# Neighbour-list scratch laid over the group-key buffer, and a small Pool memset placed after each gather descriptor

A Trainium2 kernel in raw Bass, reviewed for correctness before it was run.

## The reference

~~~python
import numpy as np
import jax
import jax.numpy as jnp
def _softmax(x, axis=-1):
    return jax.nn.softmax(x, axis=axis)
def _gelu(x):
    return jax.nn.gelu(x, approximate=True)
def _silu(x):
    return jax.nn.silu(x)
def _sigmoid(x):
    return jax.nn.sigmoid(x)
def _layernorm(x, axis=-1, eps=1e-05):
    m = jnp.mean(x, axis=axis, keepdims=True)
    v = jnp.var(x, axis=axis, keepdims=True)
    return (x - m) / jnp.sqrt(v + eps)
def _scatter_add(tgt, idx, src, axis=0):
    return tgt.at[idx].add(src)
def _segment_sum(src, seg, n):
    return jax.ops.segment_sum(src, seg, n)
kernel_name = 'mk_adj_resnorm_d4_adj_r2_6f4469'
def setup_inputs(seed: int=0):
    np.random.seed(seed)
    _w = jnp.asarray
    def _rec_inputs():
        import jax
        import jax.numpy as jnp
        _gk = jax.random.key(seed)
        x = -0.0005146 + 1 * jax.random.normal(jax.random.fold_in(_gk, 1), (8, 1024, 128), jnp.float32)
        _a = jax.random.bernoulli(jax.random.fold_in(_gk, 2), 0.015625, (8, 1024, 1024))
        adj = _a.astype(jnp.int32)
        return (x, adj)
    x, adj = _rec_inputs()
    def _L0_gnn_setup():
        import jax, jax.numpy as jnp
        import numpy as np
        B, N, C, OUT, S = (4, 1024, 128, 128, 25)
        DENSITY = 0.008
        key = jax.random.key(seed)
        kA, kX, kW = jax.random.split(key, 3)
        A = jax.random.bernoulli(kA, DENSITY, (B, N, N)).astype(jnp.int32)
        X = jax.random.normal(kX, (B, N, C), dtype=jnp.float32)
        W = jax.random.normal(kW, (2 * C, OUT), dtype=jnp.float32) * np.float32(1.0 / np.sqrt(2 * C))
        b = jnp.zeros((OUT,), dtype=jnp.float32)
        return {'A': A, 'X': X, 'W': W, 'b': b}
    _L0_gnn_all = _L0_gnn_setup()
    _L0_gnn_in = {k: v for k, v in _L0_gnn_all.items() if k in ('W', 'b')}
    del _L0_gnn_all
    def _L1_gnn_setup():
        import jax, jax.numpy as jnp
        import numpy as np
        ALPHA = 0.2
        SCALE_ATT = 1.0
        NEG_MASK = -9000000000000000.0
        key = jax.random.key(seed)
        k1, k2, k3, k4 = jax.random.split(key, 4)
        B, N, Din, Dout = (32, 512, 128, 128)
        h = jax.random.normal(k1, (B, N, Din), dtype=jnp.float32)
        adj = jax.random.randint(k2, (B, N, N), 0, 2, dtype=jnp.int32)
        W = jax.random.normal(k3, (Dout, Din), dtype=jnp.float32) * (1.0 / np.sqrt(Din))
        b = jnp.zeros((Dout,), dtype=jnp.float32)
        a = jax.random.normal(k4, (2 * Dout,), dtype=jnp.float32) * 0.1
        return {'h': h, 'adj': adj, 'W': W, 'b': b, 'a': a}
    _L1_gnn_all = _L1_gnn_setup()
    _L1_gnn_in = {k: v for k, v in _L1_gnn_all.items() if k in ('W', 'b', 'a')}
    del _L1_gnn_all
    def _L2_gnn_setup():
        import jax, jax.numpy as jnp
        import numpy as np
        ALPHA = 0.2
        NEG_BIG = -9000000000000000.0
        key = jax.random.key(seed)
        k1, k2, k3, k4 = jax.random.split(key, 4)
        B, N, Fin, Fout = (16, 512, 128, 128)
        h = jax.random.normal(k1, (B, N, Fin), dtype=jnp.float32)
        adj = jax.random.randint(k2, (B, N, N), 0, 2, dtype=jnp.int32)
        def xavier(k, shape, gain=1.414):
            fan_in, fan_out = (shape[0], shape[1])
            bound = gain * np.sqrt(6.0 / (fan_in + fan_out))
            return jax.random.uniform(k, shape, jnp.float32, -bound, bound)
        W = xavier(k3, (Fin, Fout))
        a = xavier(k4, (2 * Fout, 1))
        return {'h': h, 'adj': adj, 'W': W, 'a': a}
    _L2_gnn_all = _L2_gnn_setup()
    _L2_gnn_in = {k: v for k, v in _L2_gnn_all.items() if k in ('W', 'a')}
    del _L2_gnn_all
    def _L3_gnn_setup():
        import jax, jax.numpy as jnp
        import numpy as np
        B, N, H = (64, 512, 128)
        NEG = -1000.0
        key = jax.random.key(seed)
        k = jax.random.split(key, 6)
        s = 1.0 / np.sqrt(H).astype(np.float32)
        return {'inputs': jax.random.normal(k[0], (B, N, H), dtype=jnp.float32), 'dep_adjs': jax.random.randint(k[1], (B, N, N), 0, 2, dtype=jnp.int32), 'att_W': jax.random.normal(k[2], (H, H), dtype=jnp.float32) * s, 'W0': jax.random.normal(k[3], (H, H), dtype=jnp.float32) * s, 'b0': jnp.zeros((H,), dtype=jnp.float32), 'W1': jax.random.normal(k[4], (H, H), dtype=jnp.float32) * s, 'b1': jnp.zeros((H,), dtype=jnp.float32)}
    _L3_gnn_all = _L3_gnn_setup()
    _L3_gnn_in = {k: v for k, v in _L3_gnn_all.items() if k in ('att_W', 'W0', 'b0', 'W1', 'b1')}
    del _L3_gnn_all
    return {'x': x, 'adj': adj, 'L0_gnn_W': _L0_gnn_in['W'], 'L0_gnn_b': _L0_gnn_in['b'], 'L1_gnn_W': _L1_gnn_in['W'], 'L1_gnn_b': _L1_gnn_in['b'], 'L1_gnn_a': _L1_gnn_in['a'], 'L2_gnn_W': _L2_gnn_in['W'], 'L2_gnn_a': _L2_gnn_in['a'], 'L3_gnn_att_W': _L3_gnn_in['att_W'], 'L3_gnn_W0': _L3_gnn_in['W0'], 'L3_gnn_b0': _L3_gnn_in['b0'], 'L3_gnn_W1': _L3_gnn_in['W1'], 'L3_gnn_b1': _L3_gnn_in['b1']}
def reference(x, adj, L0_gnn_W, L0_gnn_b, L1_gnn_W, L1_gnn_b, L1_gnn_a, L2_gnn_W, L2_gnn_a, L3_gnn_att_W, L3_gnn_W0, L3_gnn_b0, L3_gnn_W1, L3_gnn_b1):
    import jax
    import jax.numpy as jnp
    def _L0_gnn_ref(A, X, W, b):
        import jax, jax.numpy as jnp
        import numpy as np
        B, N, C, OUT, S = (4, 1024, 128, 128, 25)
        DENSITY = 0.008
        mask = A != 0
        neg_inf = jnp.float32(-jnp.inf)
        pri = -jnp.arange(N, dtype=jnp.float32)
        scores = jnp.where(mask, pri, neg_inf)
        vals, idx = jax.lax.top_k(scores, S)
        valid = vals > neg_inf
        feats = jax.vmap(lambda x, i: x[i])(X, idx)
        feats = jnp.where(valid[..., None], feats, neg_inf)
        agg = feats.max(axis=2)
        degree = mask.sum(axis=-1)
        agg = jnp.where((degree <= S)[..., None], jnp.maximum(agg, 0.0), agg)
        h = jnp.concatenate([X, agg], axis=-1)
        out = jax.nn.relu(jnp.einsum('bnf,fo->bno', h, W) + b)
        return out
    def _L1_gnn_ref(h, adj, W, b, a):
        import jax, jax.numpy as jnp
        import numpy as np
        ALPHA = 0.2
        SCALE_ATT = 1.0
        NEG_MASK = -9000000000000000.0
        z = jnp.einsum('bnd,od->bno', h, W) + b
        Dout = z.shape[-1]
        a1, a2 = (a[:Dout], a[Dout:])
        s1 = jnp.einsum('bnd,d->bn', z, a1)
        s2 = jnp.einsum('bnd,d->bn', z, a2)
        e = jax.nn.leaky_relu(s1[:, :, None] + s2[:, None, :], negative_slope=ALPHA)
        e = jnp.where(adj > 0, e, NEG_MASK) * SCALE_ATT
        attention = jax.nn.softmax(e, axis=-1)
        h_prime = jnp.einsum('bij,bjd->bid', attention, z)
        return jax.nn.elu(h_prime)
    def _L2_gnn_ref(h, adj, W, a):
        import jax, jax.numpy as jnp
        import numpy as np
        ALPHA = 0.2
        NEG_BIG = -9000000000000000.0
        Fout = W.shape[1]
        Wh = jnp.einsum('bnf,fo->bno', h, W)
        a1, a2 = (a[:Fout, 0], a[Fout:, 0])
        f1 = Wh @ a1
        f2 = Wh @ a2
        e = jax.nn.leaky_relu(f1[:, :, None] + f2[:, None, :], negative_slope=ALPHA)
        attention = jnp.where(adj > 0, e, jnp.float32(NEG_BIG))
        attention = jax.nn.softmax(attention, axis=2)
        h_prime = jnp.einsum('bij,bjo->bio', attention, Wh)
        return jax.nn.elu(h_prime)
    def _L3_gnn_ref(inputs, dep_adjs, att_W, W0, b0, W1, b1):
        import jax, jax.numpy as jnp
        import numpy as np
        B, N, H = (64, 512, 128)
        NEG = -1000.0
        mask = jnp.where(dep_adjs == 1, 0.0, NEG).astype(inputs.dtype)
        q = jnp.einsum('bnh,hk->bnk', inputs, att_W)
        score = jnp.einsum('bnk,bmk->bnm', q, inputs) / jnp.sqrt(jnp.asarray(H, inputs.dtype))
        att_adjs = jax.nn.softmax(score + mask, axis=-1)
        x = inputs
        for W, b in ((W0, b0), (W1, b1)):
            xw = jnp.einsum('bnh,hk->bnk', x, W) + b
            x = jnp.tanh(jnp.einsum('bnm,bmk->bnk', att_adjs, xw))
        return x
    x = _layernorm(x + _L0_gnn_ref(adj, x, L0_gnn_W, L0_gnn_b), axis=-1)
    x = _layernorm(x + _L1_gnn_ref(x, adj, L1_gnn_W, L1_gnn_b, L1_gnn_a), axis=-1)
    x = _layernorm(x + _L2_gnn_ref(x, adj, L2_gnn_W, L2_gnn_a), axis=-1)
    x = _layernorm(x + _L3_gnn_ref(x, adj, L3_gnn_att_W, L3_gnn_W0, L3_gnn_b0, L3_gnn_W1, L3_gnn_b1), axis=-1)
    return x
_drawn_inputs = setup_inputs
def setup_inputs(seed=0):
    import zlib
    import numpy as np
    out = dict(_drawn_inputs(seed))
    spreads = {'L0_gnn_b': (0.0, 0.1),
     'L1_gnn_b': (0.0, 0.1),
     'L3_gnn_b0': (0.0, 0.1),
     'L3_gnn_b1': (0.0, 0.1)}
    factors = {}
    for name, (base, spread) in spreads.items():
        noise = np.random.default_rng([zlib.crc32(name.encode()), seed]).standard_normal(out[name].shape)
        drawn = base * np.exp(spread * noise) if base else spread * noise
        out[name] = jnp.asarray(drawn.astype(out[name].dtype))
    for name, factor in factors.items():
        out[name] = (out[name] * factor).astype(out[name].dtype)
    return out
~~~

## The kernel before

This version passed the check below.

Parts that the change does not touch are left out, as marked.

~~~python
import concourse.bass as bass
from concourse import mybir
from contextlib import ExitStack
F32 = mybir.dt.float32
BF16 = mybir.dt.bfloat16
F32R = mybir.dt.float32r
I32 = mybir.dt.int32
U32 = mybir.dt.uint32
ALU = mybir.AluOpType
ACT = mybir.ActivationFunctionType
AX = mybir.AxisListType
P = 128
SAMPLES = 25
NEG_SLOPE = 0.2
EPS = 1e-5
GROUP = 4
PARTS = 3
HALF = 4
RING = 3
LOWEST = -3.0e38
MASKED = 1000.0
GATHERED = 20
GATHERED_FIRST = 13
PICKED = SAMPLES - GATHERED
PICKED_FIRST = SAMPLES - GATHERED_FIRST
X_PARTS = 2
CHUNKS = 2
RSQRT_GUESS = float(0x5f3759df)
class Signal:
    def __init__(self, ctx, nc, name, per, unit=1, ahead=0, first=None):
        self.sem = ctx.enter_context(nc.semaphore(name))
        self.per, self.unit, self.ahead = per, unit, ahead
        self.extra = 0 if first is None else first - per
    def at(self, b, k):
        extra = 0 if isinstance(b, int) and b == 0 else self.extra
        return b * (self.per * self.unit) + (k + self.ahead + extra) * self.unit
    def raised_by(self, instruction):
        return instruction.then_inc(self.sem, self.unit)
class Steps:
    def __init__(self, eng):
        self.settle = eng.drain
    def done(self, instruction):
        pass
    def link(self, instruction):
        self.settle()
FIRST_TILES = 12
FIRST_POOL = {3: 0, 7: 1, 11: 2, 15: 3, 19: 4, 23: 5}
FIRST_LISTS = 16
FIRST_FEEDS = {13: 0, 17: 1}
ATTENTION_PICKS = {2: 4, 4: 5, 6: 6}
FEED_PLACE = {0: 0, 1: 1, 2: 2, 3: 7}
FEED = {0: (1, 2), 1: (1, 3), 2: (2, 0), 3: (2, 1)}
SIDE = {"layer 0": [("keys", 1, 1)],
        "gat 1": [("members", 1, 1)],
        "gat 1 heads": [("keys", 1, 2), ("pool", 1, 0)],
        "gat 2": [("members", 1, 2)],
        "gat 2 heads": [("keys", 1, 3), ("pool", 1, 1)],
        "attention": [("members", 1, 3), ("pool", 1, 2)],
        "steps": [("pool", 1, 3), ("keys", 2, 0), ("members", 2, 0), ("pool", 1, 4)],
        "last step": [("pool", 1, 5)],
        "end": [("pool", 1, 6), ("pool", 1, 7)]}
def gathered_slots(b):
    return GATHERED_FIRST if isinstance(b, int) and b == 0 else GATHERED
def picked_slots(b):
    return SAMPLES - gathered_slots(b)
def tops(b):
    return -(-gathered_slots(b) // 8) * 8
def ring_tiles(i, tiles):
    return len(range(i, tiles, RING))
def exists(b, ahead, graphs, in_loop):
    return in_loop or b + ahead < graphs
def build_graph_layers(nc, x, adj, w0, b0, w1, b1, a1, w2, a2, watt, w3a, b3a, w3b, b3b, out):
    B, N, C = x.shape
    T = N // P
    PAIRS = T // 2
    G = N // GROUP
    GP = P // GROUP
    LOOPED = B - 2
    TOP = tops(1)
    assert C == P and T == 2 * HALF and LOOPED % 2 == 0
    x_rows = x.rearrange("b n c -> (b n) c")
    x_tiles = x.rearrange("b (t p) c -> b p t c", p=P)
    out_tiles = out.rearrange("b (t p) c -> b p t c", p=P)
    adj_tiles = adj.rearrange("b (t p) m -> b t p m", p=P)
    with ExitStack() as ctx:
        def sb(name, shape, dt=F32):
            return ctx.enter_context(nc.sbuf_tensor(name, shape, dt))
        def ps(name, shape, dt=F32):
            return ctx.enter_context(nc.psum_tensor(name, shape, dt))
        def signal(name, per, unit=1, ahead=0, first=None):
            return Signal(ctx, nc, name, per, unit, ahead, first)
        ident = sb("ident", [P, P])
        ident_bf = sb("ident_bf", [P, P], BF16)
        ident_masked = sb("ident_masked", [P, P], BF16)
        minus_one = sb("minus_one", [P, 1])
        pack_w = sb("pack_w", [P, GP], BF16)
        group_key = sb("group_key", [P, G])
        w0_sb = sb("w0_sb", [P, 2, P])
        bias_parts = sb("bias_parts", [PARTS, 4, 1, P], BF16)
        ones_bf = sb("ones_bf", [PARTS, P], BF16)
        gat_w1 = sb("gat_w1", [P, P])
        gat_wt0 = sb("gat_wt0", [P, P])
        gat_a = [sb(f"gat_a{l}", [P, 2]) for l in range(2)]
        gat_srow = [sb(f"gat_srow{l}", [P, 2, P]) for l in range(2)]
        b1_row = sb("b1_row", [1, P])
        b1_col = sb("b1_col", [P, 1])
        score_bias = sb("score_bias", [P, 2])
        neg_score_bias = sb("neg_score_bias", [P, 2])
        watt_sb = sb("watt_sb", [P, P])
        w3_sb = [sb(f"w3_sb{l}", [P, P]) for l in range(2)]
        count_through = sb("count_through", [P, P], BF16)
        count_rest = sb("count_rest", [P, P], BF16)
        adj_in = sb("adj_in", [P, 2, N], I32)
        adj_bf = sb("adj_bf", [P, 2, N], BF16)
        adj_less_1 = sb("adj_less_1", [P, 2, N], BF16)
        adj_t = [sb(f"adj_t{i}", [P, T, N], BF16) for i in range(2)]
        degree = [sb(f"degree{i}", [P, T]) for i in range(2)]
        isolated = [sb(f"isolated{i}", [P, T]) for i in range(2)]
        connected = [sb(f"connected{i}", [P, T]) for i in range(2)]
        pool_floor = [sb(f"pool_floor{i}", [P, T]) for i in range(2)]
        keys = sb("keys", [P, 2, G])
        top_keys = sb("top_keys", [P, 2, TOP])
        top_int = sb("top_int", [P, 2, TOP], I32)
        top_base = sb("top_base", [P, 2, TOP], I32)
        top_bit = sb("top_bit", [P, GROUP, 2, TOP], I32)
        members = sb("members", [P, 2, GROUP, TOP])
        top_members = sb("top_members", [P, 2, TOP])
        missing = sb("missing", [P, 2, GATHERED])
        row_base = sb("row_base", [P, 1])
        row_f = sb("row_f", [P, 2, GATHERED])
        rows = sb("rows", [P, T, GATHERED], U32)
        gathered = sb("gathered", [P, RING, GATHERED * C])
        running = [sb(f"running{h}", [P, T, N // 2], BF16) for h in range(2)]
        hot = [sb(f"hot{c}", [P, T // CHUNKS, N // 2], F32R) for c in range(CHUNKS)]
        x_parts = [sb(f"x_part{i}", [P, T, C], F32R) for i in range(X_PARTS)]
        best_t = sb("best_t", [P, N])
        pooled = sb("pooled", [P, T, C])
        xs = [sb(f"xs{i}", [P, T, C]) for i in range(2)]
        xt = sb("xt", [P, N])
        row_gain = sb("row_gain", [P, N])
        queries = row_gain
        work = sb("work", [P, 3, N])
        relu_part = work[:, 0, :].rearrange("p (t c) -> p t c", t=T)
        exp_part = work[:, 1, :].rearrange("p (t c) -> p t c", t=T)
        probs_t = sb("probs_t", [P, T, N])
        pooled_t = probs_t[:, 0, :]
        bias_in = work[0:PARTS, 1, P:P + 4 * P].rearrange("p (b a c) -> p b a c", b=4, a=1)
        gat_w = [probs_t[:, 0, 0:P], gat_w1[:, :]]
        gat_wt = [gat_wt0[:, :], probs_t[:, 0, P:2 * P]]
        bias_rest = work[0:PARTS, 2, 0:4 * P].rearrange("p (b a c) -> p b a c", b=4, a=1)
        bias_part = work[0:PARTS, 2, 4 * P:6 * P].bitcast(BF16).rearrange("p (b a c) -> p b a c", b=4, a=1)
        gat_arep = [work[:, 0, l * 2 * P:(l + 1) * 2 * P].rearrange("p (h c) -> p h c", h=2) for l in range(2)]
        b1_rep = work[:, 1, 0:P]
        group_key_i = row_gain[:, 0:G].bitcast(I32)
        values = sb("values", [P, T, C + 1])
        head = xt[:, :].rearrange("p (t c) -> p t c", t=T)
        iso_row = work[0:1, 2, :]
        x_sum = sb("x_sum", [P, 2])
        value_sum = sb("value_sum", [1, C + 1])
        n_nodes = sb("n_nodes", [1, 1])
        top_score = sb("top_score", [P, 2])
        recip_diag = sb("recip_diag", [P, 2, P])
        neg_top = sb("neg_top", [P, 1])
        crest = sb("crest", [P, 1])
        row_shift = sb("row_shift", [P, 1])
        col_shift = sb("col_shift", [P, 1])
        col_gap = sb("col_gap", [P, T])
        col_gain = sb("col_gain", [P, T])
        recip = sb("recip", [P, T])
        neg_max = sb("neg_max", [P, T])
        row_sum = sb("row_sum", [P, T])
        stats = sb("stats", [P, T, 6])
        moments = sb("moments", [P, T, 2])
        rstd = sb("rstd", [P, T])
        spread = sb("spread", [P, T])
        guess = sb("guess", [P, T], I32)
        error = sb("error", [P, T])
        offset = sb("offset", [P, T])
        spare = ps("spare", [P, 512])
        turn = spare[:, :].bitcast(BF16).rearrange("p (j n) -> p j n", j=T)
        packed = ps("packed", [P, 2, G])
        big = ps("big", [P, 4 * 512])
        side = ps("side", [P, N])
        low, high = big[:, 0:N], big[:, N:2 * N]
        low_t = low.rearrange("p (t c) -> p t c", t=T)
        high_t = high.rearrange("p (t c) -> p t c", t=T)
        heads = big[:, :].rearrange("p (t c) -> p t c", t=T)
        side_t = side[:, :].rearrange("p (t c) -> p t c", t=T)
        halves = [slice(0, 512), slice(512, 1024)]
        x_split = signal("x_split", 1)
        count_psum = signal("count_psum", 2 * T)
        count_taken = signal("count_taken", 2 * T)
        hot_ready = signal("hot_ready", 2 * PICKED * CHUNKS, first=2 * PICKED_FIRST * CHUNKS)
        hot_used = signal("hot_used", 2 * PICKED * CHUNKS, first=2 * PICKED_FIRST * CHUNKS)
        pick_maxed = signal("pick_maxed", 2 * PICKED, first=2 * PICKED_FIRST)
        weights = ctx.enter_context(nc.semaphore("weights"))
        consts = ctx.enter_context(nc.semaphore("consts"))
        counting = ctx.enter_context(nc.semaphore("counting"))
        reps_ready = ctx.enter_context(nc.semaphore("reps_ready"))
        setup_psum = ctx.enter_context(nc.semaphore("setup_psum"))
        setup_done = ctx.enter_context(nc.semaphore("setup_done"))
        adj_loaded = [signal(f"adj_loaded{i}", T, 16, ahead=FIRST_TILES // 2) for i in range(2)]
        x_loaded = [signal(f"x_loaded{i}", 1, 8) for i in range(2)]
        out_stored = signal("out_stored", 1, 16, ahead=1)
        adj_converted = signal("adj_converted", T)
        adj_narrowed = signal("adj_narrowed", T)
        adj_turned = signal("adj_turned", T)
        adj_t_ready = signal("adj_t_ready", T)
        packed_ready = signal("packed_ready", PAIRS)
        packed_read = signal("packed_read", PAIRS)
        rows_ready = signal("rows_ready", PAIRS)
        rows_gathered = [signal(f"rows_gathered{i}", ring_tiles(i, T) * GATHERED, 16,
                                first=ring_tiles(i, T) * GATHERED_FIRST) for i in range(RING)]
        gathers_begun = ctx.enter_context(nc.semaphore("gathers_begun"))
        loads_begun = ctx.enter_context(nc.semaphore("loads_begun"))
        rows_pooled = signal("rows_pooled", T)
        pooled_turned = signal("pooled_turned", 2)
        pooled_t_ready = signal("pooled_t_ready", 2)
        x_turned = signal("x_turned", 8)
        xt_ready = signal("xt_ready", 8)
        sage_psum = signal("sage_psum", 2)
        iso_turned = signal("iso_turned", 1)
        iso_ready = signal("iso_ready", 1)
        norm_scale = signal("norm_scale", 4)
        x_normed = signal("x_normed", 4, ahead=1)
        x_normed2 = signal("x_normed2", 4)
        cols_psum = signal("cols_psum", 2)
        col_row_psum = signal("col_row_psum", 2)
        col_row_read = signal("col_row_read", 2)
        row_psum = signal("row_psum", 2)
        shifts_ready = signal("shifts_ready", 2)
        row_gain_ready = signal("row_gain_ready", 2)
        value_gain_ready = signal("value_gain_ready", 2)
        z_psum = signal("z_psum", 4)
        z_ready = signal("z_ready", 2)
        sum_psum = signal("sum_psum", 2)
        sum_ready = signal("sum_ready", 2)
        gat_probs = signal("gat_probs", 2 * T)
        gat_heads = signal("gat_heads", 2 * T // 2)
        gat_recip = signal("gat_recip", 2 * T // 2)
        elu_ready = signal("elu_ready", 4)
        q_psum = signal("q_psum", 1)
        q_ready = signal("q_ready", 1)
        xw_psum = signal("xw_psum", 4)
        xw_ready = signal("xw_ready", 4)
        logits_psum = signal("logits_psum", T)
        row_max = signal("row_max", T)
        att_exp = signal("att_exp", T)
        att_turned = signal("att_turned", T)
        att_t_ready = signal("att_t_ready", T)
        diag_ready = signal("diag_ready", T)
        att_heads = signal("att_heads", 4)
        att_tanh = signal("att_tanh", 4, ahead=1)
        block = ctx.enter_context(nc.Block())
        N_CONST = 9 + GROUP
        loads = [(w0_sb[:, :, :], w0.rearrange("(h p) o -> p h o", p=P)),
                 (gat_w[0], w1), (gat_w[1], w2),
                 (gat_a[0][:, :], a1.rearrange("(h p) -> p h", p=P)),
                 (gat_a[1][:, :], a2.rearrange("(h p) a -> p (h a)", p=P)),
                 (b1_row[:, :], b1.rearrange("(a c) -> a c", a=1)),
                 (b1_col[:, :], b1.rearrange("(p a) -> p a", a=1)),
                 (watt_sb[:, :], watt), (w3_sb[0][:, :], w3a), (w3_sb[1][:, :], w3b),
                 ] + [(bias_in[:, i, :, :], bias.rearrange("(a b c) -> a b c", a=1, b=1).to_broadcast([PARTS, 1, P]))
                      for i, bias in enumerate((b0, b1, b3a, b3b))]
        WEIGHTS_IN = 16 * len(loads)
        @block.sync
        def _(sp):
            def load_adj(b, t, freed=None, count=None):
                source = adj_tiles[b, t]
                if freed is not None:
                    sp.wait_ge(freed.sem, count)
                    sp.sem_inc(loads_begun, 1)
                adj_loaded[t % 2].raised_by(sp.dma_start(adj_in[:, t % 2, :], source))
            def load_next(b, t):
                load_adj(b, t, adj_converted, adj_converted.at(b, t - 1))
            def load_x(b, slot):
                if not (isinstance(b, int) and b < 2):
                    sp.wait_ge(out_stored.sem, out_stored.at(b - 1, 0))
                sp.dma_start(xs[slot][:, :, :], x_tiles[b]).then_inc(x_loaded[slot].sem, 16)
            def graph(b, slot, in_loop):
                if exists(b, 1, B, in_loop):
                    load_x(b + 1, 1 - slot)
                    for t in range(6, T):
                        load_next(b + 1, t)
                if exists(b, 2, B, in_loop):
                    for t in range(2):
                        load_next(b + 2, t)
                for t in range(T):
                    if t < 2 and exists(b, 2, B, in_loop):
                        load_adj(b, t, adj_converted, adj_converted.at(b + 2, t + 1))
                    elif t < 2 and exists(b, 1, B, in_loop):
                        load_adj(b, t, adj_converted, adj_converted.at(b + 1, T - 1 + t))
                    else:
                        load_adj(b, t, adj_narrowed, adj_narrowed.at(b, t - 1))
                if exists(b, 2, B, in_loop):
                    for t in range(2, 4):
                        load_adj(b + 2, t, adj_narrowed, adj_narrowed.at(b, t + 5))
                    for t in range(4, 6):
                        load_next(b + 2, t)
                sp.wait_ge(x_normed2.sem, x_normed2.at(b, 4))
                out_stored.raised_by(sp.dma_start(out_tiles[b], xs[slot][:, :, :]))
            sp.sem_inc(out_stored.sem, out_stored.unit)
            for t in range(2):
                load_adj(0, t)
            load_x(0, 0)
            for dst, src in loads:
                with nc.allow_non_contiguous_dma(reason="small weights"):
                    sp.dma_start(dst, src).then_inc(weights, 16)
            for t in range(2, T):
                load_next(0, t)
            for t in range(6):
                load_next(1, t)
            with sp.Fori(0, LOOPED // 2) as two:
                graph(two * 2, 0, True)
                graph(two * 2 + 1, 1, True)
            for b in range(LOOPED, B):
                graph(b, b % 2, False)
            sp.wait_ge(out_stored.sem, out_stored.at(B, 0))
        @block.gpsimd
        def _(pool):
            nc.gpsimd.memset(ident[:, :], 0.0).then_inc(consts, 1)
            nc.gpsimd.memset(pack_w[:, :], 0.0).then_inc(consts, 1)
            nc.gpsimd.memset(minus_one[:, :], -1.0).then_inc(consts, 1)
            nc.gpsimd.iota(group_key_i, pattern=[[-(1 << GROUP), G]], base=G << GROUP,
                           channel_multiplier=0).then_inc(consts, 1)
            pool.wait_ge(consts, 4)
            nc.gpsimd.affine_select(out=ident[:, :], in_=ident[:, :], compare_op=ALU.not_equal, fill=1.0,
                                    base=0, pattern=[[-1, P]], channel_multiplier=1).then_inc(consts, 1)
            for bit in range(GROUP):
                nc.gpsimd.affine_select(out=pack_w[:, :], in_=pack_w[:, :], compare_op=ALU.not_equal,
                                        fill=float(1 << bit), base=bit, pattern=[[GROUP, GP]],
                                        channel_multiplier=-1).then_inc(consts, 1)
                pool.wait_ge(consts, 6 + bit)
            nc.gpsimd.memset(value_sum[:, C:C + 1], float(N)).then_inc(consts, 1)
            nc.gpsimd.memset(n_nodes[:, :], float(N)).then_inc(consts, 1)
            steps = (count_through, 1), (count_rest, -1)
            for k, (table, step) in enumerate(steps):
                nc.gpsimd.memset(table[:, :], 2.0).then_inc(counting, 1)
            pool.wait_ge(counting, 2)
            for k, (table, step) in enumerate(steps):
                nc.gpsimd.affine_select(out=table[:, :], in_=table[:, :], compare_op=ALU.is_gt, fill=0.0, base=0,
                                        pattern=[[step, P]], channel_multiplier=-step).then_inc(counting, 1)
            pool.wait_ge(counting, 4)
            for k, (table, step) in enumerate(steps):
                nc.gpsimd.affine_select(out=table[:, :], in_=table[:, :], compare_op=ALU.not_equal, fill=1.0, base=0,
                                        pattern=[[step, P]], channel_multiplier=-step).then_inc(consts, 1)
            def gather(b, t):
                if t % 2 == 0:
                    pool.wait_ge(rows_ready.sem, rows_ready.at(b, t // 2 + 1))
                if t >= RING:
                    pool.wait_ge(rows_pooled.sem, rows_pooled.at(b, t - RING + 1))
                elif not (isinstance(b, int) and b == 0):
                    before = max(range(t, T, RING))
                    pool.wait_ge(rows_pooled.sem, rows_pooled.at(b, before + 1 - T))
                pool.sem_inc(gathers_begun, 1)
                for k in range(gathered_slots(b)):
                    rows_gathered[t % RING].raised_by(pool.indirect_dma_start(
                        out=gathered[:, t % RING, k * C:(k + 1) * C], out_offset=None, in_=x_rows,
                        in_offset=bass.IndirectOffsetOnAxis(ap=rows[:, t, k:k + 1], axis=0)))
            for t in range(T):
                gather(0, t)
            with pool.Fori(1, B) as b:
                for t in range(T):
                    gather(b, t)
        @block.scalar
        def _(act):
            def convert(b, slot, pair, graph, place):
                for t in (2 * pair, 2 * pair + 1):
                    act.wait_ge(adj_loaded[t % 2].sem, adj_loaded[t % 2].at(graph, place + 1))
                    adj_converted.raised_by(nc.scalar.activation(
                        adj_bf[:, t % 2, :], adj_in[:, t % 2, :], ACT.Copy,
                        accum_out=degree[slot][:, t:t + 1]))
            def narrow(b, t, place):
                act.wait_ge(adj_loaded[t % 2].sem, adj_loaded[t % 2].at(b, place + t // 2 + 1))
                if t >= 2:
                    act.wait_ge(logits_psum.sem, logits_psum.at(b, t - 1))
                adj_narrowed.raised_by(nc.scalar.activation(
                    adj_less_1[:, t % 2, :], adj_in[:, t % 2, :], ACT.Identity, bias=minus_one[:, 0:1]))
            def take_turned(b, slot, t):
                act.wait_ge(adj_turned.sem, adj_turned.at(b, t + 1))
                adj_t_ready.raised_by(nc.scalar.copy(adj_t[slot][:, :, t * P:(t + 1) * P], turn[:, :, :]))
            def take_count(b, h, j):
                act.wait_ge(count_psum.sem, count_psum.at(b, T * h + j + 1))
                if j == 0 and not (isinstance(b, int) and b == 0):
                    act.wait_ge(hot_ready.sem, hot_ready.at(b, (h - 1) * PICKED * CHUNKS))
                count_taken.raised_by(nc.scalar.copy(running[h][:, j, :], spare[:, :]))
            def feed(b, slot, layer, part, in_loop):
                ahead, pair = FEED[layer]
                if exists(b, ahead, B, in_loop):
                    if part == 0:
                        convert(b + ahead, (slot + ahead) % 2, pair, b, FEED_PLACE[layer])
                    else:
                        for t in (2 * pair, 2 * pair + 1):
                            take_turned(b + ahead, (slot + ahead) % 2, t)
            def take_xt(b, layer):
                if layer == 0 and not (isinstance(b, int) and b == 0):
                    act.wait_ge(x_normed.sem, x_normed.at(b, 0))
                for h in range(2):
                    act.wait_ge(x_turned.sem, x_turned.at(b, 2 * layer + h + 1))
                    xt_ready.raised_by(nc.scalar.activation(xt[:, halves[h]], low[:, halves[h]], ACT.Copy,
                                                            accum_out=x_sum[:, h:h + 1]))
            def norm_half(b, slot, layer):
                act.wait_ge(norm_scale.sem, norm_scale.at(b, layer + 1))
                for t in range(T // 2, T):
                    if layer == 3 and t == T - 1:
                        act.wait_ge(x_normed.sem, x_normed.at(b, 4))
                    last = nc.scalar.activation(xs[slot][:, t, :], xs[slot][:, t, :], ACT.Identity,
                                                scale=rstd[:, t:t + 1], bias=offset[:, t:t + 1])
                x_normed2.raised_by(last)
            def take_xw(b, step, src):
                for h in range(2):
                    tiles = slice(HALF * h, HALF * h + HALF)
                    act.wait_ge(xw_psum.sem, xw_psum.at(b, 2 * step + h + 1))
                    xw_ready.raised_by(nc.scalar.copy(values[:, tiles, 0:C], src[:, tiles, :]))
            def gat(b, slot, layer, in_loop):
                l = layer - 1
                take_xt(b, layer)
                act.wait_ge(row_psum.sem, row_psum.at(b, layer))
                act.wait_ge(shifts_ready.sem, shifts_ready.at(b, layer))
                nc.scalar.activation(col_gain[:, :], col_gap[:, :], ACT.Exp, scale=NEG_SLOPE - 1.0,
                                     bias=col_shift[:, 0:1])
                row_gain_ready.raised_by(nc.scalar.activation(row_gain[:, :], low, ACT.Exp, scale=1.0 - NEG_SLOPE,
                                                              bias=row_shift[:, 0:1]))
                value_gain_ready.raised_by(nc.scalar.activation(
                    values[:, :, C:C + 1].rearrange("p t a -> p (t a)"), col_gap[:, :], ACT.Exp))
                act.wait_ge(sum_psum.sem, sum_psum.at(b, layer))
                sum_ready.raised_by(nc.scalar.copy(value_sum[:, 0:C], side[0:1, 512:512 + C]))
                act.wait_ge(value_gain_ready.sem, value_gain_ready.at(b, layer))
                for t in range(T):
                    if t % HALF == 0:
                        act.wait_ge(z_psum.sem, z_psum.at(b, 2 * l + t // HALF + 1))
                    last = nc.scalar.activation(values[:, t, 0:C], high_t[:, t, :], ACT.Copy,
                                                scale=values[:, t, C:C + 1])
                z_ready.raised_by(last)
                feed(b, slot, layer, 0, in_loop)
                if layer == 2 and exists(b, 1, B, in_loop):
                    for j in range(T):
                        take_count(b + 1, 1, j)
                for t in range(T):
                    if t % 2 == 0:
                        act.wait_ge(gat_recip.sem, gat_recip.at(b, (l * T + t) // 2 + 1))
                    nc.scalar.activation(relu_part[:, t, :], heads[:, t, 0:C], ACT.Relu, scale=recip[:, t:t + 1])
                    last = nc.scalar.activation(exp_part[:, t, :], heads[:, t, 0:C], ACT.Exp,
                                                scale=recip[:, t:t + 1])
                    if t % 4 == 3:
                        elu_ready.raised_by(last)
                feed(b, slot, layer, 1, in_loop)
                norm_half(b, slot, layer)
            def graph(b, slot, in_loop):
                take_xt(b, 0)
                act.wait_ge(iso_turned.sem, iso_turned.at(b, 1))
                iso_ready.raised_by(nc.scalar.copy(iso_row[:, :], side[0:1, :]))
                feed(b, slot, 0, 0, in_loop)
                feed(b, slot, 0, 1, in_loop)
                norm_half(b, slot, 0)
                gat(b, slot, 1, in_loop)
                gat(b, slot, 2, in_loop)
                take_xt(b, 3)
                act.wait_ge(q_psum.sem, q_psum.at(b, 1))
                q_ready.raised_by(nc.scalar.mul(queries[:, :], high, float(C) ** -0.5))
                place = 3 if exists(b, 2, B, in_loop) else 2 if exists(b, 1, B, in_loop) else -2
                for t in range(2):
                    narrow(b, t, place)
                take_xw(b, 0, low_t)
                for t in range(T + 2):
                    if t < T:
                        act.wait_ge(row_max.sem, row_max.at(b, t + 1))
                        if t >= 3:
                            act.wait_ge(att_turned.sem, att_turned.at(b, t - 2))
                        att_exp.raised_by(nc.scalar.activation(work[:, t % 3, :], (low, high)[t % 2], ACT.Exp,
                                                               bias=neg_max[:, t:t + 1],
                                                               accum_out=row_sum[:, t:t + 1]))
                        if t + 2 < T:
                            narrow(b, t + 2, place)
                    if t >= 2:
                        act.wait_ge(att_turned.sem, att_turned.at(b, t - 1))
                        att_t_ready.raised_by(nc.scalar.copy(probs_t[:, :, (t - 2) * P:(t - 1) * P], side_t))
                for h in range(2):
                    act.wait_ge(att_heads.sem, att_heads.at(b, h + 1))
                    att_tanh.raised_by(nc.scalar.activation(xt[:, halves[h]], low[:, halves[h]], ACT.Tanh))
                take_xw(b, 1, high_t)
                feed(b, slot, 3, 0, in_loop)
                act.wait_ge(att_tanh.sem, att_tanh.at(b, 2))
                act.wait_ge(xw_ready.sem, xw_ready.at(b, 4))
                for h in range(2):
                    tiles = slice(HALF * h, HALF * h + HALF)
                    act.wait_ge(att_heads.sem, att_heads.at(b, 2 + h + 1))
                    att_tanh.raised_by(nc.scalar.activation(head[:, tiles, :], low_t[:, tiles, :], ACT.Tanh))
                feed(b, slot, 3, 1, in_loop)
                norm_half(b, slot, 3)
                if exists(b, 2, B, in_loop):
                    for j in range(T):
                        take_count(b + 2, 0, j)
            def first_feed(b, pair):
                convert(b, b, pair, 0, b * T // 2 + pair - FIRST_TILES // 2)
                for t in (2 * pair, 2 * pair + 1):
                    take_turned(b, b, t)
            act.wait_ge(consts, N_CONST)
            att_tanh.raised_by(nc.scalar.copy(ident_bf[:, :], ident[:, :]))
            nc.scalar.mul(ident_masked[:, :], ident[:, :], MASKED)
            nc.scalar.copy(group_key[:, :], group_key_i).then_inc(setup_done, 1)
            for pair in range(3):
                first_feed(0, pair)
            act.wait_ge(setup_psum, 1)
            for l in range(2):
                nc.scalar.copy(gat_wt[l], side[:, l * P:(l + 1) * P])
            nc.scalar.copy(score_bias[:, 0:1], side[:, 256:257])
            nc.scalar.mul(neg_score_bias[:, 0:1], side[:, 256:257], -1.0)
            nc.scalar.mul(score_bias[:, 1:2], side[:, 256:257], 0.0)
            nc.scalar.mul(neg_score_bias[:, 1:2], side[:, 256:257], 0.0).then_inc(setup_done, 1)
# ... lines 511 to 815 left out
        def _(dve):
# ... lines 817 to 830 left out
            def find_keys(b, slot, pair):
# ... lines 832 to 837 left out
                for i in range(2):
                    done(nc.vector.scalar_tensor_tensor(out=keys[:, i, :], in0=packed[:, i, :], scalar=0.0,
                                                        in1=group_key[:, :], op0=ALU.is_gt, op1=ALU.mult))
                settle()
                packed_read.raised_by(nc.vector.tensor_tensor(keys[:, :, :], keys[:, :, :], packed[:, :, :], ALU.add))
                settle()
                top_lists(top_keys, [keys[:, i, :] for i in range(2)], tops(b))
            def find_members(b, slot, pair):
                two = slice(2 * pair, 2 * pair + 2)
                k, n = tops(b), gathered_slots(b)
                link(nc.vector.tensor_copy(top_int[:, :, 0:k], top_keys[:, :, 0:k]))
                done(nc.vector.tensor_scalar(top_base[:, :, 0:k], top_int[:, :, 0:k], GROUP, 2,
                                             ALU.logical_shift_right, ALU.logical_shift_left))
                for bit in range(GROUP):
                    done(nc.vector.tensor_scalar(top_bit[:, bit, :, 0:k], top_int[:, :, 0:k], bit, 1,
                                                 ALU.logical_shift_right, ALU.bitwise_and))
                settle()
                for bit in range(GROUP):
                    done(nc.vector.scalar_tensor_tensor(out=members[:, :, bit, 0:k], in0=top_base[:, :, 0:k],
                                                        scalar=float(bit), in1=top_bit[:, bit, :, 0:k],
                                                        op0=ALU.subtract, op1=ALU.mult))
                settle()
                top_lists(top_members, [members[:, i, :, 0:k] for i in range(2)], k)
                first = top_members[:, :, 0:n]
                link(nc.vector.scalar_tensor_tensor(out=missing[:, :, 0:n], in0=first, scalar=0.0,
# ... lines 863 to 882 left out
            def side_work(b, slot, place, in_loop):
                stages = {"keys": find_keys, "members": find_members, "pool": pool_tile}
                for stage, ahead, i in SIDE[place]:
                    if exists(b, ahead, B, in_loop):
# ... lines 887 to 1090 left out
_INS = ['x', 'adj', 'L0_gnn_W', 'L0_gnn_b', 'L1_gnn_W', 'L1_gnn_b', 'L1_gnn_a', 'L2_gnn_W', 'L2_gnn_a',
        'L3_gnn_att_W', 'L3_gnn_W0', 'L3_gnn_b0', 'L3_gnn_W1', 'L3_gnn_b1']
def kernel(**inputs):
# ... lines 1094 to 1099 left out
    for name in _INS:
        a = _np.ascontiguousarray(inputs[name])
        arrays[f"in_{name}_dram"] = a
        args.append(nc.dram_tensor(f"in_{name}_dram", a.shape, _mybir.dt.from_np(a.dtype), kind="ExternalInput").ap())
    out = nc.dram_tensor("out_0_dram", inputs["x"].shape, _mybir.dt.float32, kind="ExternalOutput").ap()
# ... lines 1105 to 1108 left out
~~~

## The change

The per-group member scores, which `find_members` needs only briefly, no longer have their own SBUF tensor. They become a view of the first `GROUP * TOP` columns of `keys`, whose contents are spent once `top_keys` has been extracted. A small scratch tensor `pad` is added, and the Pool queue clears it after every `indirect_dma_start`, so that the row gathers are issued with a short piece of engine work between them. The result is meant to stay the same.

~~~diff
--- before.py
+++ after.py
@@ -107,8 +107,9 @@
         score_bias = sb("score_bias", [P, 2])
         neg_score_bias = sb("neg_score_bias", [P, 2])
         watt_sb = sb("watt_sb", [P, P])
         w3_sb = [sb(f"w3_sb{l}", [P, P]) for l in range(2)]
+        pad = sb('pad', [P, 28])
         count_through = sb("count_through", [P, P], BF16)
         count_rest = sb("count_rest", [P, P], BF16)
         adj_in = sb("adj_in", [P, 2, N], I32)
         adj_bf = sb("adj_bf", [P, 2, N], BF16)
@@ -122,9 +123,9 @@
         top_keys = sb("top_keys", [P, 2, TOP])
         top_int = sb("top_int", [P, 2, TOP], I32)
         top_base = sb("top_base", [P, 2, TOP], I32)
         top_bit = sb("top_bit", [P, GROUP, 2, TOP], I32)
-        members = sb("members", [P, 2, GROUP, TOP])
+        members = keys[:, :, 0:GROUP * TOP].rearrange("p i (g k) -> p i g k", g=GROUP)
         top_members = sb("top_members", [P, 2, TOP])
         missing = sb("missing", [P, 2, GATHERED])
         row_base = sb("row_base", [P, 1])
         row_f = sb("row_f", [P, 2, GATHERED])
@@ -356,8 +357,9 @@
                 for k in range(gathered_slots(b)):
                     rows_gathered[t % RING].raised_by(pool.indirect_dma_start(
                         out=gathered[:, t % RING, k * C:(k + 1) * C], out_offset=None, in_=x_rows,
                         in_offset=bass.IndirectOffsetOnAxis(ap=rows[:, t, k:k + 1], axis=0)))
+                    nc.gpsimd.memset(pad[:, :], 0.0)
             for t in range(T):
                 gather(0, t)
             with pool.Fori(1, B) as b:
                 for t in range(T):
~~~

## The check

The check is the build for the chip, then a run in the instruction-level simulator with its race detector on. The run must end, and the outputs must be finite and agree with the reference within bounds. The ways it can end:

A. it passes
B. a data race: two accesses to the same memory (SBUF, PSUM or DRAM) that nothing orders, a PSUM bank conflict among them
C. a semaphore race: a wait that different increments can meet, or an increment or clear that is not ordered with a wait and can change what the wait sees
D. deadlock or hang: instructions wait on each other for ever, whether the build finds the cycle, the simulator stops, or the run times out
E. NaN or inf turns up in an output or on the way
F. wrong values: finite, but they differ from the reference by more than the check allows
G. a read of memory that was never written or still holds another tile's data, or an access out of bounds
H. the build refuses the kernel: no space, an operand or instruction that the hardware rules do not allow, or a check of the builder such as low-precision accumulation
I. the chip stops the program with an error

## The review, before the run

**Shape and layout of the view.** `G = 1024 / 4 = 256` and `TOP = tops(1) = 24`, so `GROUP * TOP = 96` fits in the 256 columns of each `keys[:, i, :]`. The rearrange splits a contiguous run of 96 into 4 x 24. `members[:, :, bit, 0:k]` is therefore partition, 2 (step 256), k (step 1). The old tensor gave the same shape with step 96. For graph 0, `k = 16` and the unused 8 columns per group are skipped, as before. Both tensors are F32, so no dtype changes. Slicing a rearranged view is already done for `relu_part` and `bias_in`.

**Lifetime of `keys` against `members`.** Both are shown only on the Vector engine.
- `find_keys` writes all of `keys`, settles, adds `packed`, settles, and reduces into `top_keys`.
- `find_members` starts from `top_keys`: `link(nc.vector.tensor_copy(top_int[:, :, 0:k], top_keys[:, :, 0:k]))`. The `link` drains, and another `settle()` stands before the first write to `members`. Every read and in-place replacement of `keys` has finished by then.
- In the other direction, `top_lists(top_members, ...)` consumes the view, and the `link` on `missing` drains before `find_members` can end. The next `find_keys` rewrites all 256 columns, so no leftover score can enter the maxima.

**Order of stages.** `SIDE` gives keys(1,1), members(1,1), keys(1,2), members(1,2), keys(1,3), members(1,3), keys(2,0), members(2,0). Each pair shares one `ahead`, so `exists` drops both or neither. The hidden prologue should keep this pairing too, because `top_keys` is a single buffer and was already overwritten by the next `find_keys`. No pair's keys live across another pair's members.

**`packed`.** `packed_read` is raised by the add that reads it. The view does not touch PSUM, so the PE handshake is unchanged.

**Space.** The named tensors before the change total about 212,400 bytes per partition, against roughly 208 KiB usable. The change adds 112 bytes and removes 768, so the allocation shrinks even with alignment padding.

**Semaphores.** The memset carries no increment and no wait. `rows_gathered` still gets 13 or 20 increments of 16 per tile, and `gathers_begun` one per tile. Pool only becomes slower. Its waits on `rows_ready` and `rows_pooled` are unchanged, so no new cycle arises.

**`pad` itself: the place that deserves the least trust.** `nc.gpsimd.memset(pad[:, :], 0.0)` runs 8 x 13 + 7 x 8 x 20 = 1224 times on the same bytes, with no semaphore between repetitions. No instruction reads `pad`, no DMA touches it, and no other engine writes it.

The remaining pair is write after write on one engine queue. The Trainium skill's "GPSIMD Engine Reference" says that consecutive Pool instructions are no barrier between Q7 cores. Its hazard, though, is a read of partitions that a different core wrote. Here each core rewrites its own 16 partitions with the same zero, and takes its instructions in order.

The kernel already relies on ordered completion within an engine. `x_normed2.raised_by(last)` covers four activations, and `z_ready.raised_by(last)` covers eight. A detector that demands an explicit wait for every same-engine overlapping write would still object here. The visible code does not settle that: the waits in the Pool setup protect reads of freshly written data.

**Gather data.** The memset does not overlap `gathered` or `rows`, so the DMA destinations and index reads are as before. Extra Pool time can contend with Vector for the shared port, which costs time only.

**Numerics.** Arithmetic and order are unchanged. Zeros in `pad` go nowhere.

Chances: A 0.67, B 0.23, C 0.02, D 0.02, E 0.01, F 0.02, G 0.01, H 0.02, I 0.00.

Forecast: A

## The result

The version failed with a data race.

~~~text
RaceCondition: Single-core race (core 0)
WRITE(pad) without proper synchronization with prior op WRITE(pad) which is Pool instruction #24, but this WRITE is only synchronized with Pool instructions through #22.
Prior Instruction I-543 :  PL Memset out=[dt.float32@pad_set:[[28, 128], [1, 28]]] mode=Const constant=0 
Current Instruction I-547 :  PL Memset out=[dt.float32@pad_set:[[28, 128], [1, 28]]] mode=Const constant=0 
~~~

## The repair

A later version passed the same check. Against the failing version:

~~~diff
--- before.py
+++ after.py
@@ -352,19 +352,19 @@
                     pool.wait_ge(rows_pooled.sem, rows_pooled.at(b, t - RING + 1))
                 elif not (isinstance(b, int) and b == 0):
                     before = max(range(t, T, RING))
                     pool.wait_ge(rows_pooled.sem, rows_pooled.at(b, before + 1 - T))
                 pool.sem_inc(gathers_begun, 1)
                 for k in range(gathered_slots(b)):
                     rows_gathered[t % RING].raised_by(pool.indirect_dma_start(
                         out=gathered[:, t % RING, k * C:(k + 1) * C], out_offset=None, in_=x_rows,
                         in_offset=bass.IndirectOffsetOnAxis(ap=rows[:, t, k:k + 1], axis=0)))
-                    nc.gpsimd.memset(pad[:, :], 0.0)
+                    pool.drain()
             for t in range(T):
                 gather(0, t)
             with pool.Fori(1, B) as b:
                 for t in range(T):
                     gather(b, t)
         @block.scalar
         def _(act):
             def convert(b, slot, pair, graph, place):
                 for t in (2 * pair, 2 * pair + 1):
~~~

## Why

The fault is the added line `nc.gpsimd.memset(pad[:, :], 0.0)` in the loop `for k in range(gathered_slots(b))`. Each trip writes the same 28 columns of `pad` on all 128 partitions. The instruction raises no semaphore, and no Pool wait stands between one trip and the next.

Within a tile the Pool stream runs: gather, memset, gather, memset. The only call in the code between two such memsets is `pool.indirect_dma_start`. It raises `rows_gathered` when its data has landed, and Pool does not wait on that signal. Even if it did, a DMA's completion says nothing of a memset issued beside it. So when a later memset comes, nothing shows that the earlier one has finished.

The tool's message says this. Both instructions are `PL Memset` with the identical output pattern, `[[28, 128], [1, 28]]`. The prior one is Pool instruction #24, and the current one is known to be ordered only behind Pool instructions through #22. The detector does not take program order on the Pool queue as an order between two writes of the same bytes.

How Pool is known to be ordered through #22 is not shown. A possible source is the setup. The `consts` increments sum to `N_CONST` = 13, and ACT, for one, waits for all of them. A chain through other engines back to `rows_ready`, which Pool awaits before its first gather, would cover the setup and nothing later. The printout does not give the detector's numbering, so this stays an inference, and so does the reading that the pair is the first two memsets. The explanation needs neither, because any two neighbouring memsets in a tile lack an order.

The repair puts `pool.drain()` where the memset stood. That removes the only instruction that writes `pad`, so the unordered pair no longer exists. This cures the reported race by taking the access away. It is not a silencing of the check, since no conflicting pair remains. The tensor `pad` is still allocated and is now unused.

The repair does not show whether a drain beside the memset would have been enough. Keeping the memset and adding `pool.drain()` after it, or giving it a semaphore that Pool awaits before the next one, should supply the missing order: not run.

The other half of the change has nothing to do with this failure. The view `members = keys[:, :, 0:GROUP * TOP].rearrange(...)` is untouched by the repair, and the repaired version passed with it. As far as this check sees, the run therefore also clears the overlay and its lifetime against `keys`.

## On a chip

Harm on a chip is unlikely: nothing reads `pad`, every write stores zero, and by the Trainium skill's "GPSIMD Engine Reference" each Q7 core serves its own 16 partitions and starts the next instruction only after its share of the last. Only the checker objects, as far as that page and the code show; no chip run is shown.

## The review in hindsight

The review found the right line, named the right pair, and gave B 0.23, but forecast A.

The step that went wrong is "The kernel already relies on ordered completion within an engine. `x_normed2.raised_by(last)` covers four activations". Those activations write different tiles. They show that one increment may stand for earlier instructions of its engine once somebody waits on it. They do not show that two overlapping writes may go with no wait at all.

The next step, "The visible code does not settle that", passed over a closer case. Before the second tanh writes `head`, a view of `xt`, ACT runs `act.wait_ge(att_tanh.sem, att_tanh.at(b, 2))`, a wait on its own earlier writes of `xt`, although that tanh reads only `low_t`. That is a same-engine overwrite guarded by a self-wait. It is not proof, because reads of `xt` by other engines also lie between, but it points towards B.

The argument from Q7 cores and equal zeros answered what a chip would do, whereas the check asks for an order. The review was right on the `keys` overlay, the space and the semaphore counts, and the repaired version bears those out.

## What to carry to other kernels

When an instruction is added inside a loop, pair it with its own next trip: if both write the same bytes, find the wait on the earlier write's completion, or the drain, between them, on the same engine too, the PE's own matmuls and transposes of one row tile apart. This race detector reported two writes of one Pool queue even though both stored zero and nothing read the buffer. Harmless data does not count as an order, and an increment on a DMA in between says nothing of an engine write beside it.
